# A change to a kernel

A Trainium2 kernel in raw Bass. Each change is traced through the code before it is run; then its result is given, and at the end why.

## The inputs

From the reference program:

~~~python
kernel_name = 'mk_conv_seq_d2_conv_nchw512_2d7994'
~~~

The reference program's inputs, by name, type and shape:

~~~text
x: float32 [8, 512, 32, 32]
L0_conv_gn_w: float32 [512]
L0_conv_gn_b: float32 [512]
L0_conv_qkv_w: float32 [1536, 512]
L0_conv_out_w: float32 [512, 512]
L0_conv_out_b: float32 [512]
L1_conv_gn_scale: float32 [512]
L1_conv_gn_bias: float32 [512]
L1_conv_wq: float32 [512, 512]
L1_conv_bq: float32 [512]
L1_conv_wk: float32 [512, 512]
L1_conv_bk: float32 [512]
L1_conv_wv: float32 [512, 512]
L1_conv_bv: float32 [512]
L1_conv_wp: float32 [512, 512]
L1_conv_bp: float32 [512]
~~~

## The kernel

This version passes the check below. Parts that the changes do not touch are left out, as marked.

~~~python
from contextlib import ExitStack
import concourse.bass as bass
from concourse import mybir
ALU = mybir.AluOpType
ACT = mybir.ActivationFunctionType
F32 = mybir.dt.float32
F32R = mybir.dt.float32r
AX_X = mybir.AxisListType.X
P = 128
B, C, N = 8, 512, 1024
KT = C // P
JT = N // P
HEADS, HD = 8, 64
PAIRS = HEADS // 2
QU = 256
TILES = QU // P
UNITS = N // QU
HALF = 512
TURNS = JT // 2
PROBS = 4
SCALE = float(C) ** -0.5
EPS0, EPS1 = 1e-5, 1e-6
GROUPS = 32
V_GNW, V_GNB, V_OB, V_GS, V_GB, V_BQ, V_BK, V_BV, V_BP = range(9)
W_QK, W_V, W_O, W_Q1, W_K1, W_P1, W_V1 = 0, 8, 12, 16, 20, 24, 28
S_QK, S_V, S_O, S_Q1, S_K1, S_M1 = 0, 8, 12, 16, 20, 24
CHUNKS = 28
def f(ap):
    return ap.bitcast(F32)
def wait(eng, sem, value):
    if isinstance(value, int) and value <= 0:
        return
    eng.wait_ge(sem, value)
# ... lines 34 to 36 left out
class Slots:
# ... lines 38 to 46 left out
        self.per_full, self.per_act, self.per_dve = len(w.items), w.act[-1], w.dve[-1]
# ... lines 48 to 53 left out
    def slot(self, it):
        return self.pos[it] % 2
    def full(self, b, it):
        return b * self.per_full + (len(self.pre) + self.pos[it] + 1)
    def act_done(self, b, it):
        return b * self.per_act + (self.pre_act[-1] + self.act[self.pos[it] + 1])
    def dve_done(self, b, it):
        return b * self.per_dve + (self.pre_dve[-1] + self.dve[self.pos[it] + 1])
    def act_before(self, b):
        return b * self.per_act + self.pre_act[-1]
    def dve_before(self, b):
        return b * self.per_dve + self.pre_dve[-1]
    def wait_free(self, eng, act_released, dve_released, b, it):
        n = self.pos[it] - 2
        if n < 0 and isinstance(b, int) and b == 0:
            kind = self.pre[n][0]
            n += len(self.pre)
            act, dve = self.pre_act[n + 1], self.pre_dve[n + 1]
        else:
            kind = self.items[n][0]
            back = 0 if n >= 0 else len(self.items)
            act = self.pre_act[-1] + self.act[n + back + 1] - (self.act[-1] if back else 0)
            dve = self.pre_dve[-1] + self.dve[n + back + 1] - (self.dve[-1] if back else 0)
        if kind in self.act_kinds:
            wait(eng, act_released, b * self.per_act + act)
        if kind in self.dve_kinds:
            wait(eng, dve_released, b * self.per_dve + dve)
# ... lines 81 to 85 left out
def split_weights(nc, w_in, scratch, vecs, b2):
    with ExitStack() as ctx:
        def sb(name, shape, dt=F32):
            return ctx.enter_context(nc.sbuf_tensor(name, shape, dt))
        def sem(name):
            return ctx.enter_context(nc.semaphore(name))
# ... lines 92 to 94 left out
        both = sb("w_split", [P, 2, 4, 2, HALF], F32R)
# ... lines 96 to 99 left out
        pair_in, hi_done, lo_done = sem("w_pair_in"), sem("w_hi"), sem("w_lo")
# ... lines 101 to 106 left out
        def _(sp):
            for g in range(groups):
                if g < groups - 1:
                    if g >= 2:
                        sp.wait_ge(lo_done, g - 1)
# ... lines 112 to 115 left out
                if g >= 1:
                    sp.wait_ge(lo_done, g)
                    sp.dma_start(scratch[:, 4 * g - 4:4 * g], f(both[:, (g - 1) % 2])).then_inc(stored[(g - 1) % 2], 16)
            sp.wait_ge(lo_done, groups)
# ... lines 120 to 123 left out
        def _(act):
            for g in range(groups):
# ... lines 126 to 131 left out
                nc.scalar.activation(both[:, g % 2, :, 0, :], source(g), ACT.Copy).then_inc(hi_done, 1)
        @block.vector
        def _(dve):
            for g in range(groups):
                dve.wait_ge(hi_done, g + 1)
                nc.vector.tensor_tensor(both[:, g % 2, :, 1, :], source(g), f(both[:, g % 2, :, 0, :]),
                                        ALU.subtract).then_inc(lo_done, 1)
            dve.wait_ge(bias_done, 1)
            nc.vector.tensor_tensor(b2[:], bias[:, 0:KT], vecs[:, V_BP, :], ALU.add).then_inc(b2_done, 1)
# ... lines 141 to 154 left out
class Norm:
    CHAIN = 6
    def __init__(self, nc, tag, sb, sem, eps, weight, shift, averager, minus_half):
# ... lines 158 to 169 left out
        self.halves = sem(f"{tag}_halves")
# ... lines 171 to 176 left out
        self.lo_done = sem(f"{tag}_lo_done")
    def tile_stats(self, dve, n, ct, x):
        v = self.nc.vector
        for k in range(2):
            v.bn_stats(self.stats[:, ct, k, :], x[:, k * HALF:(k + 1) * HALF]).then_inc(self.halves, 1)
        wait_apart(dve, self.halves, n * (2 * KT) + (2 * ct + 2), self.passed)
# ... lines 183 to 186 left out
    def after_means(self, dve, n, psum, released, released_count):
# ... lines 188 to 195 left out
        v.tensor_tensor(self.var[:], self.var[:], self.mv[:, :, 1], ALU.add).then_inc(self.chain, 1)
# ... lines 197 to 199 left out
    def after_vars(self, psum, released):
        self.nc.vector.tensor_scalar(self.vareps[:], psum, self.eps, None, ALU.add).then_inc(released, 1)
# ... lines 202 to 213 left out
    def tile_hi(self, act, n, ct, x, out):
        act.wait_ge(self.chain, n * self.CHAIN + 6)
        self.nc.scalar.activation(out, x, ACT.Identity, bias=self.b[:, ct:ct + 1],
                                  scale=self.a[:, ct:ct + 1]).then_inc(self.hi_done, 1)
# ... lines 218 to 222 left out
    def tile_lo(self, pool, n, ct, x, hi, out):
        pool.wait_ge(self.mid_done, n * KT + (ct + 1))
        self.nc.gpsimd.tensor_tensor(out, x, f(hi), ALU.subtract).then_inc(self.lo_done, 1)
# ... lines 226 to 229 left out
def attend_heads(nc, x, x1, scratch, vecs, tables):
    with ExitStack() as ctx:
        def sb(name, shape, dt=F32):
            return ctx.enter_context(nc.sbuf_tensor(name, shape, dt))
        def sem(name):
            return ctx.enter_context(nc.semaphore(name))
        U = HEADS * UNITS
        TILES_KEPT = 6
        LAG = 2
        BEHIND = 3
        ident = tables[:, 0:P]
        norm = Norm(nc, "gn0", sb, sem, EPS0, vecs[:, V_GNW, :], vecs[:, V_GNB, :], tables[:, P:2 * P],
                    tables[:, 2 * P:2 * P + KT])
        w_qk = sb("w_qk", [P, 2, 2, KT, P], F32R)
        w_vo = sb("w_vo", [P, 4, 2, HALF], F32R)
        n_hi = sb("n_hi", [P, KT, N], F32R)
        n_lo = sb("n_lo", [P, KT, N], F32R)
        vt = sb("vt", [P, JT, HEADS, P], F32R)
        q_st = sb("q_st", [P, 2, N], F32R)
        k_hi = sb("k_hi", [P, 2, N], F32R)
        k_lo = sb("k_lo", [P, 2, N], F32R)
        probs = sb("probs", [P, TILES_KEPT, N])
        pt_hi = sb("pt_hi", [P, TURNS, 2, QU], F32R)
        pt_lo = sb("pt_lo", [P, TURNS, 2, QU], F32R)
        side = sb("side", [P, 2, QU])
        o_mid = sb("o_mid", [P, 2, N])
        o_hi = sb("o_hi", [P, PAIRS, N], F32R)
        o_lo = sb("o_lo", [P, PAIRS, N], F32R)
        x_in = sb("x_in", [P, 2, N])
        neg_max = sb("neg_max", [P, TILES_KEPT])
        total = sb("total", [P, TILES_KEPT])
        inverse = sb("inverse", [P, TILES_KEPT])
        slot = ctx.enter_context(nc.psum_tensor("slot", [P, 2, 2 * HALF], F32))
        turn = ctx.enter_context(nc.psum_tensor("turn", [P, 2, 2, QU], F32))
        mix = ctx.enter_context(nc.psum_tensor("mix", [P, 2, HALF], F32))
        x_loaded = [sem("x_loaded0"), sem("x_loaded1")]
# ... lines 266 to 277 stand in the diff
        turn_full = sem("turn_full")
        turn_hi = sem("turn_hi")
        turn_lo = sem("turn_lo")
        mixed = sem("mixed")
        side_ready = sem("side_ready")
        mix_added = sem("mix_added")
        pair_hi = sem("pair_hi")
        pair_lo = sem("pair_lo")
        STATS_AT, MEANS_AT, VARS_AT, COEF_AT, NORM_AT = 1, 6, 8, 9, 27
        def projected_at(s):
            if s >= U:
                return HEADS, s - U
            if s % 2 == 0 and s // UNITS + 1 < HEADS:
                return s // UNITS + 1, (s % UNITS) // 2
            return None
        def order(last):
            items = []
            for s in range(U):
                items.append(("S", s, 0))
                if projected_at(s):
                    items.append(("QK",) + projected_at(s))
                items.append(("S", s, 1))
                if s < LAG:
                    items += [("V", 2 * s), ("V", 2 * s + 1)]
                if not last and s in (MEANS_AT, VARS_AT):
                    items.append(("GN", s))
            if not last:
                items += [("QK", HEADS, 0), ("QK", HEADS, 1)]
            return items + [("OUT", m) for m in range(KT)]
        pre = [("GN", "means"), ("GN", "vars"), ("QK", 0, 0), ("QK", 0, 1)]
# ... lines 308 to 316 stand in the diff
            def load_x(b, i):
                sp.dma_start(x_in[:, i % 2], x[b, i * P:(i + 1) * P, :]).then_inc(x_loaded[i % 2], 16)
            def load_qk(h):
                sp.dma_start(f(w_qk[:, h % 2].rearrange("p a k m -> p (a k m)")),
                             scratch[:, S_QK + h % HEADS].rearrange("p a n -> p (a n)")).then_inc(qk_loaded[h % 2], 16)
            def load_vo(c, chunk, loaded):
                sp.dma_start(f(w_vo[:, c]), scratch[:, chunk + c]).then_inc(loaded[c], 16)
            for i in range(KT):
                if i >= 2:
                    sp.wait_ge(norm.tiles, i - 1)
                load_x(0, i)
            for c in range(2):
                load_qk(c)
            for i in range(2):
                sp.wait_ge(norm.tiles, KT - 1 + i)
                load_x(0, i)
            for c in range(4):
                load_vo(c, S_V, v_loaded)
            for i in range(2, KT):
                sp.wait_ge(norm.lo_done, i - 1)
                load_x(0, i)
            def body(b, last):
# ... lines 339 to 349 stand in the diff
                    sp.wait_ge(slot_full, b * ring.per_full + (ring.full(0, ("QK", HEADS, 1)) - ring.per_full))
# ... lines 351 to 360 stand in the diff
                    load_vo(c, S_O, o_loaded)
                if not last:
                    for i in range(2, KT):
                        sp.wait_ge(norm.tiles, b * KT + (KT + i - 1))
                        load_x(b + 1, i)
                sp.wait_ge(slot_full, r.full(b, ("QK", 1, 1)))
                load_qk(3)
                if not last:
                    for i in range(2):
                        sp.wait_ge(norm.tiles, b * KT + (2 * KT - 1 + i))
                        load_x(b + 1, i)
                for h in range(4, HEADS if last else HEADS + 2):
                    sp.wait_ge(slot_full, r.full(b, ("QK", h - 2, 1)))
                    load_qk(h)
                if not last:
                    for i in range(2, KT):
# ... lines 377 to 394 stand in the diff
        @block.tensor
        def _(pe):
            def project_qk(r, b, h, half, kts):
                item = ("QK", h, half)
                cols = slice(half * HALF, (half + 1) * HALF)
                at = r.slot(item) if h else half
                for kt in kts:
                    if kt == 0 and half == 0:
                        pe.wait_ge(qk_loaded[h % 2], b * (8 * HEADS) + 16 * (h // 2 + 1))
                    if kt == 0 and h == 0:
                        pe.wait_ge(dve_released, half + 1)
                    if kt == 0 and h:
                        r.wait_free(pe, act_released, dve_released, b, item)
                    if h % HEADS == 0 and half == 0:
                        pe.wait_ge(norm.lo_done, (b + (h // HEADS)) * KT + (kt + 1))
                    mm = three(nc, slot[:, at, 0:HALF], w_qk[:, h % 2, 0, kt], w_qk[:, h % 2, 1, kt],
                               n_hi[:, kt, cols], n_lo[:, kt, cols], kt == 0, kt == KT - 1)
                if kt == KT - 1:
                    mm.then_inc(slot_full, 1)
            norm.mean_matmul(pe, 0, slot[:, 0, 0:KT]).then_inc(slot_full, 1)
            norm.var_matmul(pe, 0, slot[:, 1, 0:KT]).then_inc(slot_full, 1)
            pe.wait_ge(zeroed, 1)
            for half in range(2):
                project_qk(ring, 0, 0, half, range(KT))
            def body(b, last):
                r = ring_last if last else ring
                def project_v(i):
                    r.wait_free(pe, act_released, dve_released, b, ("V", i))
                    for kt in range(KT):
                        if i == 0:
                            pe.wait_ge(v_loaded[kt], b * 16 + 16)
                        for jj in range(2):
                            js = slice((2 * i + jj) * P, (2 * i + jj + 1) * P)
                            mm = three(nc, slot[:, r.slot(("V", i)), jj * HALF:(jj + 1) * HALF],
# ... lines 429 to 453 stand in the diff
                    wait(pe, turn_lo, b * (TURNS * U) + (TURNS * u + a - 1))
                    for jj in range(2):
                        for t in range(TILES):
                            mm = nc.tensor.transpose(turn[:, a % 2, jj, t * P:(t + 1) * P],
                                                     probs[:, (TILES * u + t) % TILES_KEPT,
                                                           (2 * a + jj) * P:(2 * a + jj + 1) * P], ident)
                    mm.then_inc(turn_full, 1)
                def mix_item(k):
                    u, a = k // TURNS, k % TURNS
                    pe.wait_ge(turn_lo, b * (TURNS * U) + (k + 1))
                    if k == 0:
                        pe.wait_ge(dve_released, r.dve_done(b, ("V", JT // 2 - 1)))
                    if a == 0:
                        wait(pe, mix_added, b * U + (u - 1))
                    for n, part in enumerate((pt_hi, pt_lo)):
                        for jj in range(2):
                            mm = nc.tensor.matmul(mix[:, u % 2, 0:QU], vt[:, 2 * a + jj, u // UNITS, :], part[:, a, jj, :],
                                                  start=(n == 0 and a + jj == 0),
                                                  stop=(n == 1 and a == TURNS - 1 and jj == 1))
                    mm.then_inc(mixed, 1)
                def project_out(m, pairs):
                    if 0 in pairs:
                        r.wait_free(pe, act_released, dve_released, b, ("OUT", m))
                        pe.wait_ge(o_loaded[m], b * 16 + 16)
                    w = w_vo[:, m].rearrange("p a (k m) -> p a k m", k=KT)
                    for kt in pairs:
                        if m == 0:
                            pe.wait_ge(pair_lo, b * PAIRS + (kt + 1))
                        for half in range(2):
                            cols = slice(half * HALF, (half + 1) * HALF)
                            mm = three(nc, slot[:, r.slot(("OUT", m)), cols], w[:, 0, kt], w[:, 1, kt],
                                       o_hi[:, kt, cols], o_lo[:, kt, cols], kt == 0, kt == PAIRS - 1)
                    if PAIRS - 1 in pairs:
                        mm.then_inc(slot_full, 1)
                def group_stats(s, product):
                    r.wait_free(pe, act_released, dve_released, b, ("GN", s))
                    product(pe, b + 1, slot[:, r.slot(("GN", s)), 0:KT]).then_inc(slot_full, 1)
                for s in range(U + LAG):
                    part = projected_at(s)
                    for a in range(TURNS):
                        if s >= LAG:
                            turn_item(s - LAG, a)
                            k = TURNS * (s - LAG) + a - BEHIND
                            if k >= 0:
                                mix_item(k)
# ... lines 499 to 509 stand in the diff
                        project_v(2 * s + 1)
                    if not last and s == MEANS_AT:
                        group_stats(s, norm.mean_matmul)
                    if not last and s == VARS_AT:
                        group_stats(s, norm.var_matmul)
                for k in range(TURNS * U - BEHIND, TURNS * U):
                    mix_item(k)
                for m in range(2):
                    project_out(m, range(PAIRS - 1))
                for m in range(2):
                    project_out(m, [PAIRS - 1])
                for m in range(2, KT):
                    project_out(m, range(PAIRS))
            over_batches(pe, body)
        @block.scalar
        def _(act):
# ... lines 526 to 541 stand in the diff
                    act.wait_ge(slot_full, r.full(b, ("V", i)))
                    for jj in range(2):
                        src = slot[:, r.slot(("V", i)), jj * HALF:(jj + 1) * HALF].rearrange("p (g e d) -> p g e d", g=PAIRS, e=2)
                        dst = vt[:, 2 * i + jj].rearrange("p (g e) (w d) -> p g (e w) d", e=2, w=2)[:, :, 0:4:3]
                        done = nc.scalar.activation(dst, src, ACT.Copy)
                    done.then_inc(act_released, 1)
                def exponentials(u, t):
# ... lines 549 to 557 stand in the diff
                    act.wait_ge(turn_full, b * (TURNS * U) + (TURNS * u + a + 1))
                    wait(act, mixed, b * (TURNS * U) + (TURNS * (u - 1) + a + 1))
                    nc.scalar.activation(pt_hi[:, a], turn[:, a % 2], ACT.Copy).then_inc(turn_hi, 1)
                def sides(u):
                    odd = (u // UNITS) % 2
                    to, frm = (slice(HD, P), slice(0, HD)) if odd else (slice(0, HD), slice(HD, P))
                    act.wait_ge(mixed, b * (TURNS * U) + TURNS * (u + 1))
                    wait(act, mix_added, b * U + (u - 1))
                    nc.scalar.activation(side[to, u % 2, :], mix[frm, u % 2, 0:QU], ACT.Copy).then_inc(side_ready, 1)
                def pair_his(u):
                    g = u // (2 * UNITS)
                    act.wait_ge(mix_added, b * U + (u + 1))
                    nc.scalar.activation(o_hi[:, g, :], o_mid[:, g % 2], ACT.Copy).then_inc(pair_hi, 1)
                for s in range(U + LAG + 2):
                    turned = LAG <= s < U + LAG
                    part = projected_at(s) if s < U + (0 if last else LAG) else None
                    if turned:
                        turn_his(s - LAG, 0)
                    if LAG < s <= U:
                        exponentials(s - 1, 1)
                    if turned:
                        turn_his(s - LAG, 1)
                    if s < U and part:
# ... lines 581 to 600 stand in the diff
                        norm.tile_hi(act, b + 1, ct, x_in[:, ct % 2], n_hi[:, ct])
            over_batches(act, body)
        @block.vector
        def _(dve):
            nc.vector.memset(f(k_lo[HD:P, :, :]), 0.0).then_inc(zeroed, 1)
            for ct in range(KT):
                dve.wait_ge(x_loaded[ct % 2], 16 * (ct // 2 + 1))
                norm.tile_stats(dve, 0, ct, x_in[:, ct % 2])
            dve.wait_ge(slot_full, 1)
            norm.after_means(dve, 0, slot[:, 0, 0:KT], dve_released, 1)
            dve.wait_ge(slot_full, 2)
            norm.after_vars(slot[:, 1, 0:KT], dve_released)
            norm.coefficients(dve, 0)
            for ct in range(KT):
# ... lines 615 to 625 stand in the diff
                qk_lo(ring, 0, 0, half)
            def body(b, last):
                r = ring_last if last else ring
                def v_lo(i):
                    dve.wait_ge(act_released, r.act_done(b, ("V", i)))
                    for jj in range(2):
                        src = slot[:, r.slot(("V", i)), jj * HALF:(jj + 1) * HALF].rearrange("p (g e d) -> p g e d", g=PAIRS, e=2)
                        heads = vt[:, 2 * i + jj].rearrange("p (g e) (w d) -> p g (e w) d", e=2, w=2)
                        done = nc.vector.tensor_tensor(heads[:, :, 1:3], src, f(heads[:, :, 0:4:3]), ALU.subtract)
                    done.then_inc(dve_released, 1)
                def maxima(u, t):
                    k = (TILES * u + t) % TILES_KEPT
                    dve.wait_ge(slot_full, r.full(b, ("S", u, t)))
                    nc.vector.tensor_reduce(neg_max[:, k:k + 1], slot[:, r.slot(("S", u, t)), :], AX_X, ALU.max,
                                            negate=True).then_inc(max_ready, 1)
                def inverses(u, t):
                    k = (TILES * u + t) % TILES_KEPT
                    dve.wait_ge(act_released, r.act_done(b, ("S", u, t)))
                    nc.vector.reciprocal(inverse[:, k:k + 1], total[:, k:k + 1]).then_inc(inverse_ready, 1)
                def turn_los(u, a):
                    dve.wait_ge(turn_hi, b * (TURNS * U) + (TURNS * u + a + 1))
                    nc.vector.tensor_tensor(pt_lo[:, a], turn[:, a % 2], f(pt_hi[:, a]), ALU.subtract).then_inc(turn_lo, 1)
                def add_sides(u):
                    own = slice(HD, P) if (u // UNITS) % 2 else slice(0, HD)
                    at = (u % UNITS) * QU
                    dve.wait_ge(side_ready, b * U + (u + 1))
                    g = u // (2 * UNITS)
                    if u % (2 * UNITS) == 0:
                        wait(dve, pair_lo, b * PAIRS + (g - 1))
                    nc.vector.tensor_tensor(o_mid[own, g % 2, at:at + QU], mix[own, u % 2, 0:QU], side[own, u % 2, :], ALU.add
# ... lines 656 to 689 stand in the diff
                        v_lo(2 * s)
                        v_lo(2 * s + 1)
                    if last:
                        continue
                    if STATS_AT <= s < STATS_AT + KT:
                        ct = s - STATS_AT
                        dve.wait_ge(x_loaded[ct % 2], x_count(b, ct))
                        norm.tile_stats(dve, b + 1, ct, x_in[:, ct % 2])
                    if s == MEANS_AT:
                        dve.wait_ge(slot_full, r.full(b, ("GN", s)))
                        norm.after_means(dve, b + 1, slot[:, r.slot(("GN", s)), 0:KT], dve_released,
                                         r.dve_done(b, ("GN", s)))
                    if s == VARS_AT:
                        dve.wait_ge(slot_full, r.full(b, ("GN", s)))
                        norm.after_vars(slot[:, r.slot(("GN", s)), 0:KT], dve_released)
                    if s == COEF_AT:
                        norm.coefficients(dve, b + 1)
                    if NORM_AT <= s < NORM_AT + KT:
                        norm.tile_mid(dve, b + 1, s - NORM_AT, x_in[:, (s - NORM_AT) % 2])
# ... lines 709 to 712 left out
        def _(pool):
            norm.power(pool, dve_released, 2)
# ... lines 715 to 743 left out
def attend_single(nc, x1, out, scratch, vecs, b2, tables):
    with ExitStack() as ctx:
        def sb(name, shape, dt=F32):
            return ctx.enter_context(nc.sbuf_tensor(name, shape, dt))
        def sem(name):
            return ctx.enter_context(nc.semaphore(name))
        ident = tables[:, 0:P]
        norm = Norm(nc, "gn1", sb, sem, EPS1, vecs[:, V_GS, :], vecs[:, V_GB, :], tables[:, P:2 * P],
# ... lines 752 to 757 left out
        k_hi = sb("k1_hi", [P, KT, N], F32R)
# ... lines 759 to 763 left out
        probs = sb("probs1", [P, PROBS, N])
        pt_hi = sb("pt1_hi", [P, JT, QU], F32R)
        pt_lo = sb("pt1_lo", [P, JT, QU], F32R)
        x_in = sb("x1_in", [P, 2, N])
# ... lines 768 to 771 left out
        slot = ctx.enter_context(nc.psum_tensor("slot1", [P, 2, 2 * HALF], F32))
        turn = ctx.enter_context(nc.psum_tensor("turn1", [P, 2, 2, QU], F32))
        mix = ctx.enter_context(nc.psum_tensor("mix1", [P, 2, HALF], F32))
        x_loaded = [sem("x1_loaded0"), sem("x1_loaded1")]
        w_loaded = {k: sem(f"w1_loaded_{k}") for k in "qkm"}
        y_stored = [sem("y1_stored0"), sem("y1_stored1")]
        slot_full = sem("slot1_full")
        act_released = sem("act1_released")
        dve_released = sem("dve1_released")
# ... lines 781 to 785 left out
        turn_full = sem("turn1_full")
# ... lines 787 to 790 left out
        U = UNITS
# ... lines 792 to 803 left out
        ring = Slots(pre, order(False), ("K", "V", "Q", "S"), ("K", "V", "Q", "GN"))
        ring_last = Slots(pre, order(True), ring.act_kinds, ring.dve_kinds, ring)
        def x_count(b, k):
            return b * (8 * 3 * KT) + 16 * (KT + k // 2 + 1)
        def residual_load(last, u):
            return u if last else (4, 5, 10, 11)[u]
        block = ctx.enter_context(nc.Block())
        @block.sync
        def _(sp):
            def load_x(b, i):
                sp.dma_start(x_in[:, i % 2], x1[b, i * P:(i + 1) * P, :]).then_inc(x_loaded[i % 2], 16)
# ... lines 815 to 820 left out
            for i in range(KT):
                if i < 2:
                    sp.wait_ge(norm.tiles, KT - 1 + i)
                else:
                    sp.wait_ge(norm.lo_done, i - 1)
                load_x(0, i)
            def body(b, last):
                def residual(u):
                    sp.dma_start(x_in[:, u % 2].rearrange("p (k n) -> p k n", k=KT),
                                 x1[b, :, u * QU:(u + 1) * QU].rearrange("(k p) n -> p k n", p=P)
                                 ).then_inc(x_loaded[u % 2], 16)
                def store(u):
                    sp.wait_ge(mix_added, b * (KT * U) + KT * (u + 1))
                    sp.dma_start(out[b, :, u * QU:(u + 1) * QU].rearrange("(k p) n -> p k n", p=P),
                                 x_in[:, u % 2].rearrange("p (k n) -> p k n", k=KT)).then_inc(y_stored[u % 2], 16)
                if last:
                    for u in range(U):
                        wait(sp, y_stored[u % 2], b * 32 + 16 * (u // 2))
# ... lines 839 to 843 left out
                for i in range(KT):
                    if i >= 2:
                        sp.wait_ge(norm.tiles, b * KT + (KT + i - 1))
                    elif isinstance(b, int):
                        sp.wait_ge(norm.lo_done, KT - 1 + i)
                    else:
                        sp.wait_ge(y_stored[i], b * 32)
# ... lines 851 to 856 left out
                for i in range(KT):
                    if i < 2:
                        sp.wait_ge(y_stored[i], b * 32 + 16)
                    else:
                        sp.wait_ge(norm.lo_done, b * KT + (KT + i - 1))
                    load_x(b + 1, i)
                for u in (2, 3):
                    sp.wait_ge(norm.lo_done, b * KT + (KT + u + 1))
# ... lines 865 to 868 left out
            for k in range(2):
                sp.wait_ge(y_stored[k], 32 * B)
        @block.tensor
        def _(pe):
            norm.mean_matmul(pe, 0, slot[:, 0, 0:KT]).then_inc(slot_full, 1)
            norm.var_matmul(pe, 0, slot[:, 1, 0:KT]).then_inc(slot_full, 1)
            for k in "kmq":
                pe.wait_ge(w_loaded[k], 16)
            def body(b, last):
                r = ring_last if last else ring
                def project_k(m):
                    r.wait_free(pe, act_released, dve_released, b, ("K", m))
                    for half in range(2):
                        cols = slice(half * HALF, (half + 1) * HALF)
                        for kt in range(KT):
                            if m == 0 and half == 0:
                                pe.wait_ge(norm.lo_done, b * KT + (kt + 1))
                            ms = slice(m * P, (m + 1) * P)
                            mm = three(nc, slot[:, r.slot(("K", m)), cols], w_k[:, kt, 0, ms], w_k[:, kt, 1, ms],
                                       n_hi[:, kt, cols], n_lo[:, kt, cols], kt == 0, kt == KT - 1)
                    mm.then_inc(slot_full, 1)
                def project_v(i):
                    r.wait_free(pe, act_released, dve_released, b, ("V", i))
                    for jj in range(2):
                        js = slice((2 * i + jj) * P, (2 * i + jj + 1) * P)
                        for kt in range(KT):
                            mm = three(nc, slot[:, r.slot(("V", i)), jj * HALF:(jj + 1) * HALF],
                                       n_hi[:, kt, js], n_lo[:, kt, js], w_m[:, kt, 0, :], w_m[:, kt, 1, :],
                                       kt == 0, kt == KT - 1)
                    mm.then_inc(slot_full, 1)
                def project_q(u):
                    r.wait_free(pe, act_released, dve_released, b, ("Q", u))
                    cols = slice(u * QU, (u + 1) * QU)
                    for m in range(KT):
                        for kt in range(KT):
                            ms = slice(m * P, (m + 1) * P)
                            mm = three(nc, slot[:, r.slot(("Q", u)), m * QU:(m + 1) * QU],
                                       w_q[:, kt, 0, ms], w_q[:, kt, 1, ms],
                                       n_hi[:, kt, cols], n_lo[:, kt, cols], kt == 0, kt == KT - 1)
                    mm.then_inc(slot_full, 1)
                def scores(u, t):
                    r.wait_free(pe, act_released, dve_released, b, ("S", u, t))
                    if t == 0:
                        pe.wait_ge(act_released, r.act_done(b, ("Q", u)))
                        pe.wait_ge(dve_released, r.dve_done(b, ("Q", u)))
                    qs = slice(t * P, (t + 1) * P)
                    for half in range(2):
                        cols = slice(half * HALF, (half + 1) * HALF)
                        for kt in range(KT):
                            mm = three(nc, slot[:, r.slot(("S", u, t)), cols], q_hi[:, u % 2, kt, qs], q_lo[:, u % 2, kt, qs],
                                       k_hi[:, kt, cols], k_lo[:, kt, cols], kt == 0, kt == KT - 1)
                    mm.then_inc(slot_full, 1)
                def turns(u):
                    pe.wait_ge(probs_ready, b * (TILES * U) + TILES * (u + 1))
                    for a in range(TURNS):
                        wait(pe, turn_lo, b * (TURNS * U) + (TURNS * u + a - 1))
                        for jj in range(2):
                            for t in range(TILES):
                                mm = nc.tensor.transpose(turn[:, a % 2, jj, t * P:(t + 1) * P],
                                                         probs[:, (TILES * u + t) % PROBS,
                                                               (2 * a + jj) * P:(2 * a + jj + 1) * P], ident)
                        mm.then_inc(turn_full, 1)
                def mixes(u):
                    pe.wait_ge(turn_lo, b * (TURNS * U) + TURNS * (u + 1))
                    for ot in range(KT):
                        wait(pe, mix_added, b * (KT * U) + (KT * u + ot - 1))
                        os = slice(ot * P, (ot + 1) * P)
                        for j in range(JT):
                            mm = three(nc, mix[:, ot % 2, 0:QU], v_hi[:, j, os], v_lo[:, j, os], pt_hi[:, j, :], pt_lo[:, j, :],
                                       j == 0, j == JT - 1)
                        mm.then_inc(mix_full, 1)
# ... lines 940 to 1016 left out
        def _(dve):
# ... lines 1018 to 1027 left out
            def body(b, last):
# ... lines 1029 to 1046 left out
                def maxima(u, t):
                    k = (TILES * u + t) % PROBS
                    n = b * (TILES * U) + (TILES * u + t + 1)
                    dve.wait_ge(slot_full, r.full(b, ("S", u, t)))
                    nc.vector.tensor_reduce(neg_raw[:, k:k + 1], slot[:, r.slot(("S", u, t)), :], AX_X, ALU.max,
                                            negate=True).then_inc(raw_ready, 1)
                    dve.wait_ge(raw_ready, n)
                    nc.vector.tensor_scalar(neg_max[:, k:k + 1], neg_raw[:, k:k + 1], SCALE, None, ALU.mult
                                            ).then_inc(max_ready, 1)
                def inverses(u, t):
                    k = (TILES * u + t) % PROBS
                    dve.wait_ge(act_released, r.act_done(b, ("S", u, t)))
                    nc.vector.reciprocal(inverse[:, k:k + 1], total[:, k:k + 1]).then_inc(inverse_ready, 1)
# ... lines 1060 to 1124 left out
def two_attentions(nc, x, w_in, v_in, t_in, out):
    x1 = nc.dram_tensor("x1", (B, C, N), F32, kind="Internal").ap()
    scratch = nc.dram_tensor("w_split_dram", (P, CHUNKS, 2, HALF), F32, kind="Internal").ap()
    with ExitStack() as ctx:
        vecs = ctx.enter_context(nc.sbuf_tensor("vecs", [P, 9, KT], F32))
# ... lines 1130 to 1172 left out
~~~

## The check

Each version is built for the chip and then run in the instruction-level simulator with its race detector on. The run must end, and the outputs must be finite and agree with the reference within bounds. A version can fail by a data race, a semaphore race, a deadlock, NaN or inf, wrong values, a read of memory that it has not written, or a refusal by the build. The simulator fills memory that was never written with NaN and refuses most reads of bytes that still belong to an earlier tile.

## Change 1, to the kernel above

~~~diff
--- before.py
+++ after.py
@@ -266,12 +266,14 @@
         qk_loaded = [sem("wqk_loaded0"), sem("wqk_loaded1")]
         v_loaded = [sem(f"wv_loaded{i}") for i in range(4)]
         o_loaded = [sem(f"wo_loaded{i}") for i in range(4)]
+        r_loaded = [sem(f"residual_loaded{i}") for i in range(KT)]
         y_stored = [sem(f"y_stored{i}") for i in range(KT)]
         scale_passed = sem("scale_passed")
         zeroed = sem("zeroed")
         slot_full = sem("slot_full")
         act_released = sem("act_released")
         dve_released = sem("dve_released")
+        qk_his = sem("qk_his")
         max_ready = sem("max_ready")
         inverse_ready = sem("inverse_ready")
         probs_ready = sem("probs_ready")
@@ -308,9 +310,9 @@
         ring = Slots(pre, order(False), ("V", "QK", "S"), ("V", "QK", "GN", "OUT"))
         ring_last = Slots(pre, order(True), ring.act_kinds, ring.dve_kinds, ring)
         def x_count(b, k):
-            return b * (8 * 3 * KT) + 16 * (KT + k // 2 + 1)
-        def residual_load(last, m):
-            return m if last else 2 * KT + m
+            return b * (8 * 2 * KT) + 16 * (KT + k // 2 + 1)
+        def x1_tile(m):
+            return (4, 5, 2, 3)[m]
         block = ctx.enter_context(nc.Block())
         @block.sync
         def _(sp):
@@ -339,11 +341,7 @@
                 r = ring_last if last else ring
                 def store(m):
                     sp.wait_ge(dve_released, r.dve_done(b, ("OUT", m)))
-                    sp.dma_start(x1[b, m * P:(m + 1) * P, :], probs[:, m, :]).then_inc(y_stored[m], 16)
-                def next_v(c):
-                    if not last:
-                        sp.wait_ge(slot_full, r.full(b, ("OUT", c)))
-                        load_vo(c, S_V, v_loaded)
+                    sp.dma_start(x1[b, m * P:(m + 1) * P, :], probs[:, x1_tile(m), :]).then_inc(y_stored[m], 16)
                 if isinstance(b, int) and b == 0:
                     sp.wait_ge(slot_full, len(pre))
                 else:
@@ -351,10 +349,7 @@
                 load_qk(2)
                 if not last:
                     for i in range(2):
-                        if isinstance(b, int):
-                            sp.wait_ge(norm.lo_done, KT - 1 + i)
-                        else:
-                            sp.wait_ge(dve_released, b * ring.per_dve + (ring.dve_done(0, ("OUT", i + 2)) - ring.per_dve))
+                        sp.wait_ge(norm.lo_done, b * KT + (KT - 1 + i))
                         load_x(b + 1, i)
                 sp.wait_ge(slot_full, r.full(b, ("V", JT // 2 - 1)))
                 for c in range(4):
@@ -377,18 +372,15 @@
                         sp.wait_ge(norm.lo_done, b * KT + (KT + i - 1))
                         load_x(b + 1, i)
                 for m in range(KT):
-                    if m >= 2 or last:
-                        sp.wait_ge(dve_released, r.dve_done(b, ("OUT", m - 2)) if m >= 2 else
-                                   b * ring.per_dve + (ring.dve_done(0, ("OUT", m + 2)) - ring.per_dve))
-                    else:
-                        sp.wait_ge(norm.lo_done, b * KT + (2 * KT - 1 + m))
-                    load_x(b, m)
-                    if m >= 2:
-                        next_v(m - 2)
-                        store(m - 2)
-                for m in (2, 3):
-                    next_v(m)
-                    store(m)
+                    sp.wait_ge(turn_full, b * (TURNS * U) + TURNS * (U - (2 if m < 2 else 0)))
+                    sp.dma_start(probs[:, x1_tile(m), :], x[b, m * P:(m + 1) * P, :]).then_inc(r_loaded[m], 16)
+                for m in range(KT):
+                    if not last:
+                        sp.wait_ge(slot_full, r.full(b, ("OUT", m)))
+                        load_vo(m, S_V, v_loaded)
+                    if m >= 1:
+                        store(m - 1)
+                store(KT - 1)
             over_batches(sp, body)
             for m in range(KT):
                 sp.wait_ge(y_stored[m], 16 * B)
@@ -429,25 +421,23 @@
                                        n_hi[:, kt, js], n_lo[:, kt, js],
                                        w_vo[:, kt, 0, :], w_vo[:, kt, 1, :], kt == 0, kt == KT - 1)
                     mm.then_inc(slot_full, 1)
-                def scores(u, t, halves):
+                def scores(u, t):
                     h = u // UNITS
                     at = (u % UNITS) * QU + t * P
-                    for half in halves:
-                        if half == 0:
-                            r.wait_free(pe, act_released, dve_released, b, ("S", u, t))
-                        if u == 0 and t == 0 and half == 0:
-                            pe.wait_ge(act_released, r.act_before(b))
-                            pe.wait_ge(dve_released, r.dve_before(b))
-                        elif u % UNITS == 0 and t == 0 and half == 0:
-                            pe.wait_ge(act_released, r.act_done(b, ("QK", h, 1)))
-                            pe.wait_ge(dve_released, r.dve_done(b, ("QK", h, 1)))
+                    r.wait_free(pe, act_released, dve_released, b, ("S", u, t))
+                    if u == 0 and t == 0:
+                        pe.wait_ge(act_released, r.act_before(b))
+                        pe.wait_ge(dve_released, r.dve_before(b))
+                    elif u % UNITS == 0 and t == 0:
+                        pe.wait_ge(act_released, r.act_done(b, ("QK", h, 1)))
+                        pe.wait_ge(dve_released, r.dve_done(b, ("QK", h, 1)))
+                    for half in range(2):
                         cols = slice(half * HALF, (half + 1) * HALF)
                         out = slot[:, r.slot(("S", u, t)), cols]
                         nc.tensor.matmul(out, q_st[:, h % 2, at:at + P], k_hi[:, h % 2, cols], start=True, stop=False)
                         mm = nc.tensor.matmul(out, q_st[:, h % 2, at:at + P], k_lo[:, h % 2, cols],
                                               start=False, stop=True)
-                        if half == 1:
-                            mm.then_inc(slot_full, 1)
+                    mm.then_inc(slot_full, 1)
                 def turn_item(u, a):
                     if a == 0:
                         pe.wait_ge(probs_ready, b * (TILES * U) + TILES * (u + 1))
@@ -499,11 +489,9 @@
                         if s >= U:
                             if not last:
                                 project_qk(r, b, *part, [a])
-                        elif not part:
-                            scores(s, a // 2, [a % 2])
-                        elif a in (0, 3):
-                            scores(s, a // 3, range(2))
-                        else:
+                        elif a == 0 or a == (3 if part else 2):
+                            scores(s, int(a > 0))
+                        elif part and a < 3:
                             project_qk(r, b, *part, [2 * a - 2, 2 * a - 1])
                     if s < LAG:
                         project_v(2 * s)
@@ -526,16 +514,20 @@
             for ct in range(KT):
                 act.wait_ge(x_loaded[ct % 2], 16 * (2 + ct // 2 + 1))
                 norm.tile_hi(act, 0, ct, x_in[:, ct % 2], n_hi[:, ct])
-            def qk_hi(r, b, h, half):
+            def qk_first(r, b, h, half):
                 at = r.slot(("QK", h, half)) if h else half
                 act.wait_ge(slot_full, r.full(b, ("QK", h, half)) if h else 3 + half)
-                s = slot[:, at, 0:HALF]
                 cols = slice(half * HALF, (half + 1) * HALF)
-                nc.scalar.activation(q_st[0:HD, h % 2, cols], s[0:HD], ACT.Copy, scale=SCALE)
-                nc.scalar.activation(k_hi[HD:P, h % 2, cols], s[HD:P], ACT.Copy)
-                nc.scalar.activation(k_hi[0:HD, h % 2, cols], s[HD:P], ACT.Copy).then_inc(act_released, 1)
+                nc.scalar.activation(q_st[0:HD, h % 2, cols], slot[0:HD, at, 0:HALF], ACT.Copy, scale=SCALE
+                                     ).then_inc(qk_his, 1)
+                nc.scalar.activation(k_hi[HD:P, h % 2, cols], slot[HD:P, at, 0:HALF], ACT.Copy).then_inc(qk_his, 1)
+            def k_hi_again(r, h, half):
+                at = r.slot(("QK", h, half)) if h else half
+                cols = slice(half * HALF, (half + 1) * HALF)
+                nc.scalar.activation(k_hi[0:HD, h % 2, cols], slot[HD:P, at, 0:HALF], ACT.Copy).then_inc(act_released, 1)
             for half in range(2):
-                qk_hi(ring, 0, 0, half)
+                qk_first(ring, 0, 0, half)
+                k_hi_again(ring, 0, half)
             def body(b, last):
                 r = ring_last if last else ring
                 def v_hi(i):
@@ -549,9 +541,10 @@
                     i = TILES * u + t
                     act.wait_ge(max_ready, b * (TILES * U) + (i + 1))
                     wait(act, turn_full, b * (TURNS * U) + TURNS * (u - 2))
-                    if i < KT:
-                        wait(act, y_stored[i], b * 16)
                     k = i % TILES_KEPT
+                    for m in range(KT):
+                        if i == x1_tile(m):
+                            wait(act, y_stored[m], b * 16)
                     nc.scalar.activation(probs[:, k, :], slot[:, r.slot(("S", u, t)), :], ACT.Exp,
                                          bias=neg_max[:, k:k + 1], accum_out=total[:, k:k + 1]).then_inc(act_released, 1)
                 def turn_his(u, a):
@@ -581,20 +574,22 @@
                         exponentials(s, 0)
                     if turned:
                         turn_his(s - LAG, 2)
+                    if 0 <= s - LAG - 1 < U:
+                        sides(s - LAG - 1)
                     if s < U and not part:
                         exponentials(s, 0)
                     if part:
-                        qk_hi(r, b, *part)
+                        qk_first(r, b, *part)
                     if turned:
                         turn_his(s - LAG, 3)
+                    if part:
+                        k_hi_again(r, *part)
                     if s < LAG:
                         exponentials(s, 1)
                         v_hi(2 * s)
                         v_hi(2 * s + 1)
-                    if 0 <= s - LAG - 1 < U:
-                        sides(s - LAG - 1)
-                    if s >= LAG + 2 and (s - LAG - 2) % (2 * UNITS) == 2 * UNITS - 1:
-                        pair_his(s - LAG - 2)
+                    if s >= LAG + 1 and (s - LAG - 1) % (2 * UNITS) == 2 * UNITS - 1:
+                        pair_his(s - LAG - 1)
                     if not last and NORM_AT <= s < NORM_AT + KT:
                         ct = s - NORM_AT
                         act.wait_ge(x_loaded[ct % 2], x_count(b, KT + ct))
@@ -615,11 +610,12 @@
                 norm.tile_mid(dve, 0, ct, x_in[:, ct % 2])
             def qk_lo(r, b, h, half):
                 at = r.slot(("QK", h, half)) if h else half
-                dve.wait_ge(act_released, r.act_done(b, ("QK", h, half)) if h else 1 + half)
+                dve.wait_ge(qk_his, b * (4 * HEADS) + (4 * h + 2 * half + 1))
                 s = slot[:, at, 0:HALF]
                 cols = slice(half * HALF, (half + 1) * HALF)
                 nc.vector.scalar_tensor_tensor(q_st[HD:P, h % 2, cols], s[0:HD], SCALE, f(q_st[0:HD, h % 2, cols]),
                                                ALU.mult, ALU.subtract)
+                dve.wait_ge(qk_his, b * (4 * HEADS) + (4 * h + 2 * half + 2))
                 nc.vector.tensor_tensor(k_lo[0:HD, h % 2, cols], s[HD:P], f(k_hi[HD:P, h % 2, cols]), ALU.subtract
                                         ).then_inc(dve_released, 1)
             for half in range(2):
@@ -656,34 +652,36 @@
                                             ).then_inc(mix_added, 1)
                 def residual(m):
                     dve.wait_ge(slot_full, r.full(b, ("OUT", m)))
-                    dve.wait_ge(x_loaded[m % 2], x_count(b, residual_load(last, m)))
-                    nc.vector.scalar_tensor_tensor(probs[:, m, :], slot[:, r.slot(("OUT", m)), :], vecs[:, V_OB, m:m + 1],
-                                                   x_in[:, m % 2], ALU.add, ALU.add).then_inc(dve_released, 1)
+                    dve.wait_ge(r_loaded[m], b * 16 + 16)
+                    y = probs[:, x1_tile(m), :]
+                    nc.vector.scalar_tensor_tensor(y, slot[:, r.slot(("OUT", m)), :], vecs[:, V_OB, m:m + 1], y,
+                                                   ALU.add, ALU.add).then_inc(dve_released, 1)
                 for s in range(U + LAG + 2):
                     turned = LAG <= s < U + LAG
                     part = projected_at(s) if s < U + (0 if last else LAG) else None
-                    if LAG < s <= U:
-                        maxima(s - 1, 1)
                     if turned:
                         turn_los(s - LAG, 0)
                     if LAG < s <= U:
                         inverses(s - 1, 1)
-                    if s >= LAG + 2:
-                        add_sides(s - LAG - 2)
-                    if s < U and part:
+                    if s < U:
                         maxima(s, 0)
                     if turned:
                         turn_los(s - LAG, 1)
-                    if s < U and not part:
-                        maxima(s, 0)
-                    if turned:
+                        if s < U and part:
+                            inverses(s, 0)
                         turn_los(s - LAG, 2)
-                    if s < U:
+                    if 0 <= s - LAG - 1 < U:
+                        add_sides(s - LAG - 1)
+                    if s < U and not (part and turned):
                         inverses(s, 0)
+                    if LAG <= s < U and not part:
+                        maxima(s, 1)
                     if part:
                         qk_lo(r, b, *part)
                     if turned:
                         turn_los(s - LAG, 3)
+                    if LAG <= s < U and part:
+                        maxima(s, 1)
                     if s < LAG:
                         maxima(s, 1)
                         inverses(s, 1)
~~~

### Trace

1. Hunks in order.
 - Semaphores `r_loaded[4]` and `qk_his` are added. `x_count` goes to 64 per batch. `residual_load` becomes `x1_tile` = (4,5,2,3).
 - SP: stores read `probs[:, x1_tile(m)]`. The `x_in` prefetch waits on `norm.lo_done`. Residuals go by DMA into `probs` after `turn_full`. S_V loads wait on OUT.
 - PE: `scores` does both halves at once, at new positions.
 - ACT: `qk_hi` is split into `qk_first` and `k_hi_again`. The `y_stored` guards are remapped. `sides` and `pair_his` come one step earlier.
 - DVE: `qk_lo` waits on `qk_his`. `residual` works in place. Maxima, inverses and `add_sides` are reordered.

2. `x_count`. The prologue issues 8 x loads, 4 per buffer, so 64. Each non-last body issues 8 more, again 64 per buffer. For b=0, ct=0 the count is 64+16=80, the fifth load. For norm tile ct=3, k=7 gives 64+64=128, the eighth. At b=1, k=0 it is 144, the ninth. No residual load remains in `x_in`, so the counts agree.

3. Prefetch at the start of a body. `lo_done >= b*4+3+i`: for i=0 it is 3 at b=0, meaning tile ct=2, the last user of buffer 0. For i=1 it is 4, ct=3, buffer 1. `tile_lo` follows mid, which follows hi, so all readers are covered.

4. Are the `probs` slots free for the residual DMA? U=32 gives tiles 0..63. Unit 29 holds tiles 58,59 in slots 4,5. Unit 30 holds 60,61 in slots 0,1. Unit 31 holds 62,63 in slots 2,3. The m=0,1 loads wait for 4*30=120 turns, so units 0..29 are read. The m=2,3 loads wait for 128. No later exponential of the batch writes slots 4,5. This closes.

5. Next batch. Tiles 4,5,2,3 wait for `y_stored[0..3] >= b*16`, which matches the mapping. Tiles 0,1 have lost their `y_stored` wait. Does `turn_full >= b*128-8` protect slots 0,1, last read by unit 30? Alone it covers only unit 29. ACT, however, has already passed `turn_his(31,3)`, which waits for all 128 turns of the preceding batch. Closed by that earlier wait.

6. Residual addition. `r_loaded[m] >= b*16+16`, one DMA per semaphore per batch. `scalar_tensor_tensor` has one PSUM input and one SBUF input, and its output has the same access pattern as the SBUF input. The store waits for that OUT release. Legal and ordered.

7. SP order. `load_vo(m, S_V)` waits for the OUT m matmuls, the last readers of `w_vo[:, m]`. `store(m-1)` follows. OUT 2 needs residual 0, whose DMA was issued before this loop. No cycle.

8. PE positions with part, s=4. a=0 does S(4,0); a=1,2 do the four kt of QK; a=3 does S(4,1). Without part, s=5: a=0 does S(5,0), a=2 does S(5,1). Ring order is kept. S(4,1) needs exp(4,0), which ACT issues before `turn_his(2,2)`.

9. Deadlock at s=4. DVE: turn_los 0, inverses(3,1), maxima(4,0), turn_los 1, inverses(4,0), turn_los 2, add_sides(1). ACT: turn_his 0, exp(3,1), turn_his 1, exp(4,0), turn_his 2, sides(1). `sides(1)` needs mixed 8, from mix_item(7) at PE a=2. That item needs turn_lo 8, already produced at s=3. `maxima(3,1)` was issued at the end of s=3. At s=5, sides(2) needs mixed 12, at a=2 of that step, and precedes exp(5,0). S(5,1) at a=2 needs only exp(4,1). At s=34, sides(31) needs the final mix items, issued after the PE loop. No cycle.

10. `qk_his` counts. The prologue gives 1..4. For h=1, half 0, DVE waits for 5 then 6. For h=8, half 1: 35, 36. At b=1, h=1: 37. All increments come from ACT in order. DVE's read of `q_st[0:HD]` follows the first count and its read of `k_hi[HD:P]` follows the second, so the SBUF reads are ordered.

11. Release of the QK slot. `act_released` now comes from `k_hi_again`, before exp(s,1); `dve_released` comes from `qk_lo`. PE waits on both kinds, so it cannot overwrite either reader.

12. Can ACT and DVE now read one PSUM bank together? Formerly `dve.wait_ge(act_released, ...)` put DVE after all three ACT reads. Now, after count 1, DVE reads `s[0:HD]` (partitions 0-63) while ACT reads `slot[HD:P, ...]`: different quadrants. After count 2, DVE's `tensor_tensor` reads `s[HD:P]`, and ACT's `k_hi_again` reads `slot[HD:P, at, 0:HALF]`: same bank, partitions 64-127.

13. Is that pair ordered by anything else? In the prologue `k_hi_again(ring, 0, half)` directly follows `qk_first`, and DVE waits only for count 2, so both are enabled by the same completion. In the body `turn_his(…,3)` lies between. It needs turn_full, and PE's turn a=3 needs only turn_lo through a=1, which DVE produces before `qk_lo`. Neither read waits for the other. The Trainium skill, PSUM page, states that a ScalarE read and a VectorE read on one bank × quadrant at once raise `PSUM_COLLISION`, reads against reads included.

14. Remaining places. `pair_his` waits for mix_added u+1, produced by `add_sides` at the same step. `mix` reads stay ordered through `side_ready`. Five more semaphores are added; their total cannot be formed from the printed lines.

15. Weighing. Loads, counts, slots and ring order all close. The one open place is the unordered read pair on partitions 64-127 of the QK bank, enabled together already in the prologue. If the detector counts only pairs with a write, the version would pass, since the values are right either way. By the stated hardware rule it is a bank conflict, so B is the forecast, with that uncertainty.

Verdict before the run: it fails with a data race (chance of passing: 46 in 100).

### Result

The version failed with a data race.

~~~text
PsumBankConflict: PSUM bank conflict (core 0): DVE READ(slot) and the earlier Activation READ(slot) both use PSUM bank 0, partitions 64-95, and nothing orders them: the earlier instruction is Activation instruction #14 and engine DVE is only synchronized with Activation instructions through #13.
Prior Instruction I-7553 : ACT Activation out=[dt.float32r@k_hi_set:[[2048, 64], [1, 512]]] in=[dt.float32@slot_set+131072:[[2048, 64], [1, 512]], 0, 1, 0] func=ActivationFunctionType.Copy  update:S[act_released]++1
Current Instruction I-10422 : DVE TensorTensor wait:S[qk_his]>=2 out=[dt.float32r@k_lo_set:[[2048, 64], [1, 512]]] in=[dt.float32@slot_set+131072:[[2048, 64], [1, 512]], dt.float32@k_hi_set+131072:[[2048, 64], [1, 512]]] op=AluOpType.subtract  update:S[dve_released]++1
~~~

## Trying a fix

Step 13 found it: `I-10422`, the `tensor_tensor` behind `S[qk_his]>=2`, and `I-7553`, the `k_hi_again` copy, share bank 0, partitions 64-95. The second wait in `qk_lo` must cover that copy's `act_released` increment; the early `q_st` subtraction on partitions 0-63 can stay.

~~~diff
--- before.py
+++ after.py
@@ -616,5 +616,5 @@
                 nc.vector.scalar_tensor_tensor(q_st[HD:P, h % 2, cols], s[0:HD], SCALE, f(q_st[0:HD, h % 2, cols]),
                                                ALU.mult, ALU.subtract)
-                dve.wait_ge(qk_his, b * (4 * HEADS) + (4 * h + 2 * half + 2))
+                dve.wait_ge(act_released, r.act_done(b, ("QK", h, half)) if h else 1 + half)
                 nc.vector.tensor_tensor(k_lo[0:HD, h % 2, cols], s[HD:P], f(k_hi[HD:P, h % 2, cols]), ALU.subtract
                                         ).then_inc(dve_released, 1)
~~~

`act_released` rises only when `k_hi_again` completes, so the two reads of partitions 64-127 are ordered, and the earlier `k_hi` copy is covered too. The new risk is a cycle through `turn_his(s - LAG, 3)`. The turn it needs waits only for `turn_los` 0 and 1, which precede `qk_lo`, so none arises. The ring counts stay as before. A fault hidden behind this early prologue failure remains the main doubt. Chance of passing: 85 in 100.

The patched version passed the check.

The run confirms that the added order removes the conflict without a deadlock in the simulator; the patched version was not run on a chip. The patch cures the fault and keeps the early `q_st` subtraction, but gives up starting the `k_lo` subtraction before `k_hi_again`. The forecast's "`act_released` rises only when `k_hi_again` completes" is false: `exponentials` and `v_hi` raise it too, and `r.act_done` counts them in.

## Why change 1 failed

The deciding rule is in the Trainium skill's PSUM page: two engines on one bank × quadrant collide, reads against reads included. Before the change, `qk_hi` made all three copies before its `act_released` increment, and `qk_lo` waited for that count, so no overlap was possible.

On a chip, overlapping reads would raise `PSUM_COLLISION` and mostly return wrong data. How often they overlap here is not run.

The trace in hindsight. The forecast was right. Step 12 found the pair and step 13 showed that nothing orders it. One phrase in step 13 is false: "both are enabled by the same completion". Only DVE waits for count 2; `k_hi_again` has no wait and simply stands next on ScalarE's queue. Step 13 also says that in the body `turn_his(…,3)` lies between; at s=0 `turned` is false, so there `k_hi_again` directly follows `qk_first` as well. The finding depends on neither.

Step 1 says that `sides` comes one step earlier. It is still called as `sides(s - LAG - 1)` and only moves forward within the same step; of the two, only `pair_his` comes a step earlier. Step 9 places `maxima(3,1)` at the end of s=3, but s=3 has no `part`, so DVE issues it before `turn_los(1,3)`; it is still issued within s=3, which is what step 9 needs. Step 15's doubt, whether the detector counts only pairs with a write, is settled: it reports two reads.

The recounted numbers hold: `x_count` 80, 128 and 144, turns 120 and 128, `qk_his` 35, 36 and 37. The patched version no longer waits for the even `qk_his` counts, but still makes both increments, so the odd counts stay right. Steps 2 to 9 concern lines it keeps, so its pass supports them for the simulator only.

To carry over. When one wait on a finished group of PSUM reads is split into earlier counts, list every access, read or write, that the other engine still has to make on that bank and 32-partition quadrant, because even an unordered ScalarE read and VectorE read there are a conflict.
